# A change to a kernel

A Trainium2 kernel in raw Bass. Each change is traced through the code before it is run; then its result is given, and at the end why.

## The inputs

From the reference program:

~~~python
kernel_name = 'mk_seq_postln_d1_jaxref_r8_0fd8a5'
~~~

The reference program's inputs, by name, type and shape:

~~~text
L0_attn_x: float32 [32, 256, 128]
L0_attn_Ws: float32 [16, 128]
L0_attn_bs: float32 [16]
L0_attn_Wi: float32 [16, 128]
L0_attn_bi: float32 [16]
L0_attn_Wo: float32 [128, 16]
L0_attn_bo: float32 [128]
L0_attn_Wg: float32 [128, 128]
L0_attn_bg: float32 [128]
L0_attn_ln_w: float32 [128]
L0_attn_ln_b: float32 [128]
L0_attn_A: float32 [16, 16]
L0_ffn_gate_w: float32 [8, 128]
L0_ffn_gate_b: float32 [8]
L0_ffn_w1: float32 [8, 128, 176]
L0_ffn_b1: float32 [8, 176]
L0_ffn_w3: float32 [8, 128, 176]
L0_ffn_b3: float32 [8, 176]
L0_ffn_w2: float32 [8, 176, 128]
L0_ffn_b2: float32 [8, 128]
L0_ffn_sw1: float32 [128, 176]
L0_ffn_sb1: float32 [176]
L0_ffn_sw3: float32 [128, 176]
L0_ffn_sb3: float32 [176]
L0_ffn_sw2: float32 [176, 128]
L0_ffn_sb2: float32 [128]
~~~

## The kernel

This version passes the check below. Parts that the changes do not touch are left out, as marked.

~~~python
import concourse.bass as bass
from concourse import mybir
from contextlib import ExitStack
def rnn_gate_moe_block(nc, x, Ws, bs, Wi, bi, Wo, bo, Wg, bg, ln_w, ln_b, A,
                       gate_w, gate_b, w1, b1, w3, b3, w2, b2, sw1, sb1, sw3, sb3, sw2, sb2, out):
    fp32, bf16, int32 = mybir.dt.float32, mybir.dt.bfloat16, mybir.dt.int32
    ALU, ACT, AX = mybir.AluOpType, mybir.ActivationFunctionType, mybir.AxisListType
    B, S, D = x.shape
    N = A.shape[0]
    E, _, H = w1.shape
    P = 128
    STEPS = 16
    TOK = B * STEPS
    Q = TOK // P
    TILES = S // STEPS
    REST = H - P
    EPS = 1e-5
    FILLER, TAKEN = -2e30, -1e30
    ROUNDER = float(2 ** 23)
    EARLY = 12
    PAGE, HALF = 2 * P, 2
    PAGES = [-((E * (PAGE - 1) - 2 * TOK * EARLY) // PAGE)]
    PAGES.append((2 * TOK * TILES + E * (PAGE - 1)) // PAGE - PAGES[0])
    PHASES = (EARLY - 1, TILES - 1)
    STRIDE = TOK * TILES + PAGE
    ROW = D + 2
    DEST, GAIN = D, D + 1
    SLOTS_OUT = 2 * TOK * TILES
    W1A, W3A, WB, W2A, W2B, WIDE = 0, P, 2 * P, 3 * P, 4 * P, 5 * P
    BIAS = WB + REST
    REST3 = 64
    ONE, LARGE = 64, 64.0
    AT = dict(load=-56, in_stats=-44, in_rstd=-42, in_scale=-34, in_norm=-23, xnT=-18, xnT_out=-16, gate=-14, gate_out=-12, u=-4,
              ho=16, og=19, ogT=21, x1=23, mid_stats=25, mid_root0=26, mid_root1=27, mid_root2=28, mid_root3=29,
              mid_norm0=31, mid_norm1=33, second=34, x1T=36, x1T_out=38, logits=42, logits_out=43, shared=39)
    AT_OWN = {
        0: dict(AT, xnT=-19, xnT_out=-17, u=-10, gate=0, gate_out=2),
        1: dict(AT, in_norm=-17, xnT=-12, xnT_out=-11, u=-9, gate=-7, gate_out=-6)}
    GROUPS = [(0, 1), (2, 3), (4, 5), (6, 7), (8, 9), (10, 11), (12, 13), (14, 15)]
    ROUTE = dict(top=46, tanh=49, exp=51, score=54, best=56, take=60, choose=64, rank=73, place=75, weigh=77, count=77, table=78, scatter=77)
    ROUTE_LATE = {
        11: dict(top=46, tanh=46, exp=47, score=48, best=49, take=50, choose=51, rank=56, place=57, weigh=58, count=58, table=59, scatter=58),
        13: dict(top=46, tanh=48, exp=50, score=51, best=52, take=53, choose=54, rank=56, place=57, weigh=58, count=58, table=59, scatter=58),
        15: dict(top=43, tanh=43, exp=44, score=45, best=46, take=47, choose=48, rank=49, place=50, weigh=51, count=51, table=52, scatter=51)}
    PAD_AT, PAGES_FROM = 294, 260
    LOOK = 4
    NX, NW, NH, NY, NT, NE, NL, NG, NS, NP, NB = 10, 7, 3, 5, 5, 8, 5, 3, 3, 3, 4
    APART, FILL, AFTER, BETWEEN = 0, 3, 4, 4
    STAGES = ("T", "xT", "w3a", "w1a", "wb", "t3a", "za", "t3b", "zb", "silu", "down", "down_too", "out", "send")
    SPARSE = dict(zip(STAGES, (0, 0, 1, 2, 4, 2, 4, 8, 9, 12, 15, 16, 20, 21)))
    HOLE = dict(zip(STAGES, (0, 0, 1, 1, 2, 2, 3, 3, 4, 5, 7, 7, 9, 10)))
    BEHIND = dict(zip(STAGES, (0, 0, 1, 1, 1, 1, 1, 2, 2, 2, 4, 4, 4, 5)))
    DENSE = dict(zip(STAGES, (0, 0, 1, 1, 1, 1, 1, 1, 1, 1, 3, 3, 3, 4)))
    def at(what, k):
        return STEPS * k + AT_OWN.get(k, AT)[what]
    def routed(what, b):
        k = GROUPS[b][-1]
        return STEPS * k + ROUTE_LATE.get(k, ROUTE)[what]
    def event(what, n, after=0):
        found = [k for k in range(TILES) if at(what, k) == n - after]
        return found[0] if found else None
    def group(what, n):
        found = [b for b in range(len(GROUPS)) if routed(what, b) == n]
        return found[0] if found else None
    def group_of(k):
        return next(b for b, tiles in enumerate(GROUPS) if k in tiles)
    def closes(b):
        return GROUPS[b][-1] in PHASES
    def phase_of(b):
        return PHASES.index(GROUPS[b][-1])
    def lay_out_units():
        start = {at("shared", k): ("shared", k, 0) for k in range(TILES) if at("shared", k) < STEPS * TILES - 8}
        kept = [("shared", k, 1) for k in range(TILES)]
        kept += [("shared", k, 0) for k in range(TILES) if ("shared", k, 0) not in start.values()]
        for i, unit in enumerate(kept[:FILL]):
            start[PAGES_FROM - FILL + i] = unit
        among, behind = kept[FILL:len(kept) - AFTER], kept[len(kept) - AFTER:]
        n = PAGES_FROM
        for j in range(sum(PAGES)):
            start[n] = ("page", j, 0)
            n += 1
            if j % BETWEEN == BETWEEN - 1 and among:
                start[n] = among.pop(0)
                n += 1
        for unit in among + behind:
            start[n] = unit
            n += 1
        return [(n, *start[n]) for n in sorted(start)]
    UNITS = lay_out_units()
    UNIT_AT = {unit[0]: u for u, unit in enumerate(UNITS)}
    SHARED_UNIT = {unit[2:4]: u for u, unit in enumerate(UNITS) if unit[1] == "shared"}
    UNIT_OF_PAGE = {unit[2]: u for u, unit in enumerate(UNITS) if unit[1] == "page"}
    BASE_PAGE = [0, PAGES[0]]
    LATE = min(k for k in range(TILES) if at("x1T", k) >= STEPS * TILES)
    LATE_GROUP = min(b for b in range(len(GROUPS)) if routed("rank", b) >= STEPS * TILES)
    HELD = [(at("x1T", k), at("x1T_out", k) + 1) for k in range(LATE)]
    HELD += [(routed("rank", b), routed("place", b)) for b in range(LATE_GROUP)]
    HELD += [(routed("count", b), routed("table", b)) for b in range(LATE_GROUP) if closes(b)]
    def lay_out_stages():
        slots, pages = [], []
        for n, kind, *rest in UNITS:
            pace = SPARSE if n < STEPS * (TILES - 1) else HOLE if n < STEPS * TILES else BEHIND if n < PAGES_FROM else DENSE
            slot = {what: n + pace[what] for what in STAGES}
            if kind == "page":
                step = pace["xT"] - pace["T"]
                if slots:
                    slot["T"] = max(slot["T"], slots[-1]["xT"])
                if rest[0] >= NP:
                    slot["T"] = max(slot["T"], pages[-NP]["wb"] + 1 - step)
                while any(a < slot["T"] + step and slot["T"] < b or a == slot["T"] for a, b in HELD):
                    slot["T"] += 1
                slot["xT"] = max(slot["xT"], slot["T"] + step)
            if slots:
                old = slots[-1]
                if kind == "shared":
                    slot["T"] = slot["xT"] = old["xT"]
                slot["w3a"] = max(slot["w3a"], old["t3a"], slot["xT"] + (kind == "page"))
                slot["w3a"] = max(slot["w3a"], at("x1T_out", rest[0]) + 1) if kind == "shared" else slot["w3a"]
                slot["w1a"] = max(slot["w1a"], old["za"], slot["w3a"])
                slot["wb"] = max(slot["wb"], old["zb"])
                slot["wb"] = max(slot["wb"], slot["w1a"])
                slot["t3a"] = max(slot["t3a"], slot["w3a"])
                slot["za"] = max(slot["za"], slot["t3a"], slot["w1a"], slots[-2]["silu"] if len(slots) > 1 else 0)
                slot["t3b"] = max(slot["t3b"], slot["wb"], slot["t3a"])
                slot["zb"] = max(slot["zb"], slot["t3b"], slot["za"])
                slot["silu"] = max(slot["silu"], slot["zb"], slots[-NH]["down_too"] if len(slots) >= NH else 0)
                slot["down"] = max(slot["down"], slot["silu"] + 1, old["out"] + 1)
                slot["down_too"] = max(slot["down_too"], slot["down"])
                slot["out"] = max(slot["out"], slot["down_too"])
                slot["send"] = max(slot["send"], slot["out"] + 1)
                for what in STAGES:
                    slot[what] = max(slot[what], old[what])
            slots.append(slot)
            if kind == "page":
                pages.append(slot)
        return slots
    SLOT = lay_out_stages()
    def stage(what, n):
        return [u for u, slot in enumerate(SLOT) if slot[what] == n]
    def units_at(n, *whats):
        return [u for u, slot in enumerate(SLOT) if any(slot[what] == n for what in whats)]
    def pages_at(what, n):
        return [(u, UNITS[u][2]) for u in stage(what, n) if UNITS[u][1] == "page"]
    def page_start(j):
        return UNITS[UNIT_OF_PAGE[j]][0]
    LOAD_AT = []
    for j in range(sum(PAGES)):
        n = page_start(j) - LOOK
        if j >= NW:
            n = max(n, SLOT[UNIT_OF_PAGE[j - NW]]["down_too"])
        if j >= NX:
            n = max(n, SLOT[UNIT_OF_PAGE[j - NX]]["send"])
        LOAD_AT.append(max(n, LOAD_AT[-1]) if LOAD_AT else n)
    SUM_AT = {k: SLOT[UNIT_OF_PAGE[sum(PAGES) - 1]]["send"] + 4 + 3 * k for k in range(TILES)}
    SUM_SLOT = {n: k for k, n in SUM_AT.items()}
    def summed(n, after):
        return SUM_SLOT.get(n - after)
    BEGIN, END = -48, max(SUM_AT.values()) + 14
    def scatters(n):
        found = []
        for b, tiles in enumerate(GROUPS):
            first = routed("scatter", b)
            rate = 2 if tiles[-1] in ROUTE_LATE else 1
            if n >= first:
                found += [(b, i) for i in range(2 * Q * len(tiles)) if n == first + i // rate]
        return found
    xv = x.rearrange("b (k tq q) d -> k b tq (q d)", tq=STEPS // Q, q=Q)
    ov = out.rearrange("b (k tq q) d -> k b tq (q d)", tq=STEPS // Q, q=Q)
    with ExitStack() as ctx:
        def sb(name, shape, dt=fp32):
            return ctx.enter_context(nc.sbuf_tensor(name, shape, dt))
        def pb(name, shape=(P, TOK)):
            return ctx.enter_context(nc.psum_tensor(name, list(shape), fp32))
        def sem(name):
            return ctx.enter_context(nc.semaphore(name))
        xs = nc.dram_tensor("xs", (E * STRIDE + PAGE, ROW), fp32).ap()
        ys = nc.dram_tensor("ys", (SLOTS_OUT + PAGE, D), fp32).ap()
        packed = nc.dram_tensor("packed", (E, P, WIDE), fp32).ap()
        ident = sb("ident", [P, P])
        neghalf = sb("neghalf", [P, Q])
        primer = sb("primer", [P, Q])
        root_a, root_b = sb("root_a", [P, Q]), sb("root_b", [P, Q])
        tri_f, tri = sb("tri_f", [P, P]), sb("tri", [P, P], bf16)
        ones = sb("ones", [P, P], bf16)
        region_i, region = sb("region_i", [P, E], int32), sb("region", [P, E], bf16)
        lower = sb("lower", [1, E, E])
        at_i, at_f = sb("at_i", [1, max(PAGES)], int32), sb("at_f", [1, max(PAGES)])
        start_i, start_f = sb("start_i", [1, E], int32), sb("start_f", [1, E])
        pad = sb("pad", [P, HALF, ROW])
        wp = [sb(f"wp{i}", [P, WIDE]) for i in range(NW)]
        passed, jump = ([wp[i][0:1, 0:PAGES[0] * E].rearrange("p (j e) -> p j e", e=E), sb(f"late{i}", [1, PAGES[1], E])] for i in range(2))
        xpT = [sb(f"xpT{i}", [D, PAGE]) for i in range(NP)]
        ws_t, wi_t, wsi_t = xpT[0][0:N, 0:D], xpT[0][0:N, D:2 * D], xpT[2][0:N, 0:D]
        wo_t = sb("wo_t", [D, N])
        vrow, vcol = xpT[2][0:32, D:2 * D], sb("vcol", [P, 32])
        brow = sb("brow", [4 * (E + 1), P])
        wg_t, gw_t, a_t = xpT[1][:, 0:D], xpT[1][0:E, D:2 * D], sb("a_t", [N, N])
        wsiT, woT, wgT, aT = sb("wsiT", [D, P]), sb("woT", [P, D]), sb("wgT", [D, D]), sb("aT", [P, P])
        gwT = sb("gwT", [D, E])
        bu, bgh = sb("bu", [N, 1]), sb("bgh", [D, 1])
        gb = sb("gb", [P, E])
        bgc, lnw, lnb = (vcol[:, i:i + 1] for i in range(3))
        bsc, bic = vcol[0:N, 3:4], vcol[0:N, 4:5]
        weights = sb("weights", [P, E + 1, WIDE])
        xt = [sb(f"xt{i}", [P, Q, D]) for i in range(NT)]
        xn = sb("xn", [P, Q, D])
        xnT = [sb(f"xnT{i}", [D, TOK]) for i in range(2)]
        gth = [sb(f"gth{i}", [D, TOK]) for i in range(NG)]
        hT = [sb(f"hT{i}", [P, TOK]) for i in range(2)]
        og = sb("og", [D, TOK])
        x1r = [sb(f"x1r{i}", [P, Q, D]) for i in range(2)]
        x1 = sb("x1", [P, NE * 2 * Q, ROW])
        x1T = [[sb(f"x1T{h}_{i}", [D, PAGE]) for i in range(n)] for h, n in enumerate((NS, TILES))]
        yb = [sb(f"yb{k}", [P, Q, D]) for k in range(TILES)]
        NORMS = {"in": 2, "mid": 2, "out": 3}
        stats = {w: [sb(f"stats_{w}{i}", [P, Q, 6]) for i in range(NORMS[w])] for w in NORMS}
        mv = {w: [sb(f"mv_{w}{i}", [P, Q, 2]) for i in range(NORMS[w])] for w in NORMS}
        ve = {w: [sb(f"ve_{w}{i}", [P, Q]) for i in range(NORMS[w])] for w in NORMS}
        rstd = {w: [sb(f"rstd_{w}{i}", [P, Q]) for i in range(NORMS[w])] for w in NORMS}
        shift = {w: [sb(f"shift_{w}{i}", [P, Q]) for i in range(NORMS[w])] for w in NORMS}
        J = 2 * Q
        lg = [sb(f"lg{i}", [P, J, E]) for i in range(2)]
        row = {w: sb(f"row_{w}", [P, J]) for w in ("max", "sum", "inv")}
        ex8 = {w: sb(f"ex8_{w}", [P, J, E]) for w in ("ls", "th", "den", "rec", "r1", "r2", "ex", "sc", "wt")}
        bz, taken = sb("bz", [P, J, 2 * E]), sb("taken", [P, J, 2 * E])
        top, best = sb("top", [P, J, 8]), sb("best", [P, J, 8])
        sel = sb("sel", [P, J, E], bf16)
        new = sb("new", [P, E])
        held = [sb(f"held{i}", [P, E], bf16) for i in range(2)]
        srow, both = sb("srow", [P, J, E]), sb("both", [P, J])
        place = sb("place", [P, 2, J])
        place_i = [sb(f"place_i{i}", [P, 2, J], int32) for i in range(NB)]
        hot, won = sb("hot", [P, 2, J, E]), sb("won", [P, 2, J, E])
        count, over, whole = sb("count", [1, E]), sb("over", [1, E]), sb("whole", [1, E])
        rounded, skip = sb("rounded", [1, E]), sb("skip", [1, E])
        prod, upto = sb("prod", [1, E, E]), sb("upto", [1, E])
        expert_f, first_f = sb("expert_f", [1, max(PAGES)]), sb("first_f", [1, max(PAGES)])
        end_f = sb("end_f", [1, E])
        page_expert = [sb(f"page_expert{c}", [1, PAGES[c]], int32) for c in range(2)]
        page_first = [sb(f"page_first{c}", [1, PAGES[c]], int32) for c in range(2)]
        page_end = sb("page_end", [1, E], int32)
        short, room, done, behind = sb("short", [1, E]), sb("room", [1, E]), sb("done", [1, E + 1]), sb("behind", [1, E])
        left = sb("left", [1, E])
        xp = [sb(f"xp{i}", [P, HALF, ROW]) for i in range(NX)]
        t3a, t3b = [sb(f"t3a{i}", [P, PAGE]) for i in range(2)], [sb(f"t3b{i}", [REST, PAGE]) for i in range(2)]
        z, hid = [sb(f"z{i}", [P, 2 * PAGE]) for i in range(2)], [sb(f"hid{i}", [P, 2 * PAGE]) for i in range(NH)]
        yp = [sb(f"yp{i}", [P, HALF, D]) for i in range(NY)]
        yl = [weights[:, 0:E, :].rearrange("p e f -> p (e f)")[:, i * 2 * TOK:(i + 1) * 2 * TOK].rearrange(
            "p (q c d) -> p q c d", q=Q, c=2) for i in range(NL)]
        FOLD = 3
        ysum = [sb(f"ysum{i}", [P, Q - FOLD, D]) for i in range(2)]
        yo, yn = xt[0:4], [xt[4], xn, x1r[0]]
        pu = [pb(f"pu{i}") for i in range(2)]
        pm = pb("pm")
        pt, p1, p3, ph, py = pb("pt"), pb("p1"), pb("p3"), pb("ph"), pb("py")
        po = [pu[0], pu[1], pm, pt]
        def transposer(k):
            return pt if k < LATE else pu[k % 2]
        def ranker(b):
            return pt if b < LATE_GROUP else pu[LATE % 2]
        vectors_loaded, biases_loaded, rows_zeroed = sem("vectors_loaded"), sem("biases_loaded"), sem("rows_zeroed")
        state_weights_loaded, out_weights_loaded = sem("state_weights_loaded"), sem("out_weights_loaded")
        weights_zeroed, weights_loaded, gate_b_loaded = sem("weights_zeroed"), sem("weights_loaded"), sem("gate_b_loaded")
        biases_ready, packed_stored = sem("biases_ready"), sem("packed_stored")
        id_made, const_made, pool_step, consts_ready = sem("id_made"), sem("const_made"), sem("pool_step"), sem("consts_ready")
        setup_dve, setup_tr = sem("setup_dve"), sem("setup_tr")
        state_weights_ready, out_weights_ready = sem("state_weights_ready"), sem("out_weights_ready")
        x_loaded = [sem(f"x_loaded{i}") for i in range(NT)]
        bn_done = {w: sem(f"bn_done_{w}") for w in ("in", "mid", "out")}
        ve_ready = {w: sem(f"ve_ready_{w}") for w in ("in", "mid", "out")}
        mv_ready = {w: sem(f"mv_ready_{w}") for w in ("in", "mid", "out")}
        pool_r, root_step = {w: sem(f"pool_r_{w}") for w in ("in", "out")}, sem("root_step")
        shift_ready = {w: sem(f"shift_ready_{w}") for w in ("in", "mid", "out")}
        normed = {w: sem(f"normed_{w}") for w in ("in", "mid", "out")}
        xnT_ps, xnT_ready, gate_ps, gate_ready = sem("xnT_ps"), sem("xnT_ready"), sem("gate_ps"), sem("gate_ready")
        h_ps, h_ready, ho_ps, og_ready, ogT_ps = sem("h_ps"), sem("h_ready"), sem("ho_ps"), sem("og_ready"), sem("ogT_ps")
        v_ready, second_copied = sem("v_ready"), [sem(f"second_copied{i}") for i in range(NE)]
        half_kept = [sem(f"half_kept{i}") for i in range(NE)]
        x1T_ps, x1T_ready = sem("x1T_ps"), sem("x1T_ready")
        lg_ps, lg_ready, route_step, th_ready = sem("lg_ps"), sem("lg_ready"), sem("route_step"), sem("th_ready")
        held_ready, rank_ps, place_ready, gain_ready = sem("held_ready"), sem("rank_ps"), sem("place_ready"), sem("gain_ready")
        count_ps, table_step, table_ready = sem("count_ps"), sem("table_step"), sem("table_ready")
        dest_made, pad_made, pad_stored = sem("dest_made"), sem("pad_made"), sem("pad_stored")
        xs_scattered = [sem(f"xs_scattered{b}") for b in range(len(GROUPS))]
        xp_loaded, wp_loaded = [sem(f"xp_loaded{i}") for i in range(NX)], [sem(f"wp_loaded{i}") for i in range(NW)]
        xpT_ps, xpT_ready, w3_ps = sem("xpT_ps"), sem("xpT_ready"), sem("w3_ps")
        t3a_ready, t3b_ready = sem("t3a_ready"), sem("t3b_ready")
        za_ready, zb_ready, hid_ready, down_ps = sem("za_ready"), sem("zb_ready"), sem("hid_ready"), sem("down_ps")
        w1_ps, wb_ps = sem("w1_ps"), sem("wb_ps")
        evacuated, y_scattered = sem("evacuated"), [sem(f"y_scattered{i}") for i in range(NY)]
        yl_loaded, ysum_ready, yo_ready = [sem(f"yl_loaded{i}") for i in range(NL)], sem("ysum_ready"), sem("yo_ready")
        po_ps = sem("po_ps")
        out_stored = [sem(f"out_stored{i}") for i in range(3)]
        consts_set = sem("consts_set")
        block = ctx.enter_context(nc.Block())
        def wait(eng, s, v):
            if v > 0:
                eng.wait_ge(s, v)
        def step_cols(t):
            tq, q = divmod(t, Q)
            return slice(q * P + tq, (q + 1) * P, STEPS // Q)
        def x1_rows(k, c):
            first = (k % NE) * 2 * Q + c * Q
            return x1[:, first:first + Q, 0:D]
        def summed_rows(i, q):
            return po[i % 4][:, q * D:(q + 1) * D] if q < FOLD else yo[i % 4][:, q, :]
        def kept_of(k):
            return len(range(k, APART - 1, -NE))
        def x1T_half(k, h):
            return x1T[h][k if h else k % NS][:, :]
        def scattered(b):
            return 16 * 2 * Q * len(GROUPS[b])
        TABLE, ROOT = 14, 10
        b_of_phase = [group_of(k) for k in PHASES]
        IDLE = {-19: 12, -10: 4}
        GUESS = float(0x5f3759df)
        def page_done(j):
            return 32 * (j // NY + 1)
        @block.sync
        def _(sp):
            def one_row(v):
                return v.rearrange("(a d) -> a d", a=1)
            def load_x(k):
                if k >= NT:
                    sp.wait_ge(v_ready, k - NT + 1)
                sp.dma_start(xt[k % NT][:, :, :].rearrange("p q d -> p (q d)"), xv[k]).then_inc(x_loaded[k % NT], 16)
# ... lines 327 to 349 left out
            def pads():
                sp.wait_ge(table_ready, 2)
                for e in range(0, E, 2):
                    end = sp.value_load(page_end[0:1, e:e + 1], min_val=e * STRIDE, max_val=e * STRIDE + TOK * TILES)
                    sp.dma_start(xs[bass.ds(end, PAGE), :].rearrange("(p h) f -> p (h f)", h=HALF),
                                 pad[:, :, :].rearrange("p h f -> p (h f)")).then_inc(pad_stored, 16)
            def load_page(j, c):
                i = j - BASE_PAGE[c]
                if i == 0:
                    sp.wait_ge(table_ready, c + 1)
                    if c == 1:
                        sp.wait_ge(pad_stored, 16 * (1 + E))
                    for b in range(group_of(EARLY) if c else 0, len(GROUPS) if c else group_of(EARLY)):
                        sp.wait_ge(xs_scattered[b], scattered(b))
                if j == 0:
# ... lines 365 to 375 left out
            for n in range(BEGIN, END):
# ... lines 377 to 406 left out
                if k is not None:
                    sp.wait_ge(normed["mid"], k + 1)
                    sp.dma_start(x1_rows(k, 1), x1_rows(k, 0)).then_inc(second_copied[k % NE], 16)
                    if k >= APART:
                        sp.dma_start(yb[k][:, HALF:Q, :], x1_rows(k, 0)[:, HALF:Q, :]).then_inc(half_kept[k % NE], 16)
            for i in range(3):
                sp.wait_ge(out_stored[i], 16 * len(range(i, TILES, 3)))
        @block.gpsimd
        def _(g):
# ... lines 416 to 437 left out
            def rsqrt(w, turn):
                i = turn % NORMS[w]
                g.wait_ge(ve_ready[w], turn + 1)
                wait(g, normed[w], turn - NORMS[w] + 1)
                g.tensor_tensor(out=rstd[w][i][:, :], in0=ve[w][i][:, :], in1=neghalf[:, :], op=ALU.pow).then_inc(pool_r[w], 1)
# ... lines 443 to 455 left out
            def scatter_out(j):
                g.wait_ge(evacuated, UNIT_OF_PAGE[j] + 1)
                for h in range(HALF):
                    g.indirect_dma_start(out=ys[:, :],
                                         out_offset=bass.IndirectOffsetOnAxis(ap=xp[j % NX][:, h, DEST:DEST + 1].bitcast(int32), axis=0),
                                         in_=yp[j % NY][:, h, :], in_offset=None,
                                         bounds_check=SLOTS_OUT - 1, oob_is_err=False).then_inc(y_scattered[j % NY], 16)
# ... lines 463 to 483 left out
        def _(act):
# ... lines 485 to 489 left out
            def normalize(w, turn, src, dst, groups):
                i = turn % NORMS[w]
                act.wait_ge(shift_ready[w], turn + 1)
                for q in groups:
                    ins = nc.scalar.activation(dst[:, q, :], src(q), ACT.Identity, scale=rstd[w][i][:, q:q + 1],
                                               bias=shift[w][i][:, q:q + 1])
                if groups[-1] == Q - 1:
                    ins.then_inc(normed[w], 1)
            def pads():
                act.wait_ge(table_ready, 2)
                for e in range(1, E, 2):
                    end = act.value_load(page_end[0:1, e:e + 1], min_val=e * STRIDE, max_val=e * STRIDE + TOK * TILES)
                    act.dma_start(xs[bass.ds(end, PAGE), :].rearrange("(p h) f -> p (h f)", h=HALF),
                                  pad[:, :, :].rearrange("p h f -> p (h f)")).then_inc(pad_stored, 16)
            def bias_of(u, col, height, base=0):
                if UNITS[u][1] == "shared":
                    return weights[base:base + height, E, BIAS + col:BIAS + col + 1]
                return wp[UNITS[u][2] % NW][base:base + height, BIAS + col:BIAS + col + 1]
            def third_a(u):
                wait(act, za_ready, u - 1)
                act.wait_ge(w3_ps, u + 1)
                nc.scalar.activation(t3a[u % 2][:, :], p3[:, 0:PAGE], ACT.Identity, bias=bias_of(u, 1, P)).then_inc(t3a_ready, 1)
            def third_b(u):
                wait(act, zb_ready, u - 1)
                act.wait_ge(wb_ps, u + 1)
                nc.scalar.activation(t3b[u % 2][:, :], ph[REST3:REST3 + REST, 0:PAGE], ACT.Identity,
                                     bias=bias_of(u, 3, REST, REST3)).then_inc(t3b_ready, 1)
            def silu(u):
                wait(act, down_ps, u - NH + 1)
                act.wait_ge(za_ready, u + 1)
                act.wait_ge(zb_ready, u + 1)
                nc.scalar.activation(hid[u % NH][:, :], z[u % 2][:, :], ACT.Silu).then_inc(hid_ready, 1)
            for n in range(BEGIN, END):
# ... lines 523 to 561 left out
                if b is not None:
                    act.wait_ge(route_step, 22 * b + 2)
                    j = Q * len(GROUPS[b])
                    nc.scalar.activation(ex8["th"][:, 0:j, :], ex8["ls"][:, 0:j, :], ACT.Tanh, scale=0.125).then_inc(th_ready, 1)
                for u, j in pages_at("xT", n):
# ... lines 567 to 569 left out
                    nc.scalar.activation(xpT[j % NP][:, :], pt[:, 0:PAGE], ACT.Identity).then_inc(xpT_ready, 1)
                for u in units_at(n, "t3a", "t3b", "silu"):
                    if SLOT[u]["t3a"] == n:
                        third_a(u)
                    if SLOT[u]["t3b"] == n:
                        third_b(u)
                    if SLOT[u]["silu"] == n:
                        silu(u)
                for h in range(2):
                    k = summed(n, 7 + h)
# ... lines 580 to 586 left out
        def _(v):
            count_of = [0]
            def link(ins):
                count_of[0] += 1
                ins.then_inc(setup_dve, 1)
                v.wait_ge(setup_dve, count_of[0])
# ... lines 593 to 602 left out
            def sum_weights():
                v.wait_ge(state_weights_loaded, 16 * 4)
                link(tt(out=wsi_t[:, :], in0=ws_t[:, :], in1=wi_t[:, :], op=ALU.add))
            def state_weights():
                v.wait_ge(setup_tr, 1)
                t = p1
                link(nc.vector.tensor_copy(vcol[:, :], t[:, 320:352]))
                tt(out=bu[:, :], in0=bsc, in1=bic, op=ALU.add)
                nc.vector.tensor_scalar(out=bgh[:, :], in0=bgc, scalar1=0.5, scalar2=None, op0=ALU.mult)
                nc.vector.tensor_copy(wsiT[:, 0:N], t[:, 0:N])
                nc.vector.tensor_copy(wgT[:, :], t[:, 144:144 + D])
                nc.vector.tensor_copy(aT[0:N, 0:N], t[0:N, 272:272 + N]).then_inc(state_weights_ready, 1)
# ... lines 615 to 631 left out
            def expert_biases():
                v.wait_ge(weights_loaded, 16 * 14)
                v.wait_ge(setup_tr, 3)
                nc.vector.tensor_scalar(out=weights[ONE:ONE + 1, :, W2B:W2B + D], in0=weights[ONE:ONE + 1, :, W2B:W2B + D],
                                        scalar1=1.0 / LARGE, scalar2=None, op0=ALU.mult)
                nc.vector.tensor_copy(weights[:, :, BIAS:BIAS + 4],
                                      ph[:, 0:4 * (E + 1)].rearrange("p (r e) -> p e r", r=4)).then_inc(biases_ready, 1)
# ... lines 639 to 658 left out
            def scale(w, turn):
                i = turn % NORMS[w]
                v.wait_ge(pool_r[w], turn + 1)
                wait(v, normed[w], turn - NORMS[w] + 1)
                nc.vector.scalar_tensor_tensor(out=shift[w][i][:, :], in0=mv[w][i][:, :, 0], scalar=-1.0,
                                               in1=rstd[w][i][:, :], op0=ALU.mult, op1=ALU.mult).then_inc(shift_ready[w], 1)
# ... lines 665 to 679 left out
            def columns(b):
                return Q * len(GROUPS[b])
            def across(t):
                return t.unsqueeze(2).to_broadcast([P, t.shape[1], E])
            def chained(b, step):
                if step:
                    v.wait_ge(route_step, 22 * b + step)
            def route_top(b):
                j = columns(b)
                v.wait_ge(lg_ready, GROUPS[b][-1] + 1)
                nc.vector.tensor_reduce(out=row["max"][:, 0:j], in_=lg[b % 2][:, 0:j, :], op=ALU.max, axis=AX.X).then_inc(route_step, 1)
                chained(b, 1)
                tt(out=ex8["ls"][:, 0:j, :], in0=lg[b % 2][:, 0:j, :], in1=across(row["max"][:, 0:j]), op=ALU.subtract).then_inc(route_step, 1)
# ... lines 693 to 719 left out
            def route_best(b):
                j = columns(b)
                chained(b, 11)
                for i in range(j):
                    ins = nc.vector.max(out=top[:, i, :], in_=bz[:, i, 0:E])
                ins.then_inc(route_step, 1)
                chained(b, 12)
                nc.vector.tensor_copy(best[:, 0:j, 0:2], top[:, 0:j, 0:2]).then_inc(route_step, 1)
            def route_take(b):
                j = columns(b)
                chained(b, 13)
                for i in range(j):
                    ins = nc.vector.match_replace(out=taken[:, i, :], in_to_replace=best[:, i, :], in_values=bz[:, i, :], imm_value=TAKEN)
                ins.then_inc(route_step, 1)
# ... lines 734 to 779 left out
                def then(step):
                    v.wait_ge(table_step, TABLE * c + step)
# ... lines 782 to 835 left out
            def packed_of(u):
                return weights[:, E, :] if UNITS[u][1] == "shared" else wp[UNITS[u][2] % NW][:, :]
            def gate_a(u):
                wait(v, hid_ready, u - 1)
                v.wait_ge(t3a_ready, u + 1)
                v.wait_ge(w1_ps, u + 1)
                nc.vector.scalar_tensor_tensor(out=z[u % 2][:, 0:PAGE], in0=p1[:, 0:PAGE], scalar=packed_of(u)[:, BIAS:BIAS + 1],
                                               in1=t3a[u % 2][:, :], op0=ALU.add, op1=ALU.mult).then_inc(za_ready, 1)
            def gate_b(u):
                v.wait_ge(t3b_ready, u + 1)
                nc.vector.scalar_tensor_tensor(out=z[u % 2][0:REST, PAGE:2 * PAGE], in0=ph[0:REST, 0:PAGE],
                                               scalar=packed_of(u)[0:REST, BIAS + 2:BIAS + 3],
                                               in1=t3b[u % 2][:, :], op0=ALU.add, op1=ALU.mult).then_inc(zb_ready, 1)
            def result(u):
                v.wait_ge(down_ps, u + 1)
                y = py[:, 0:PAGE].rearrange("p (h d) -> p h d", h=HALF)
                if UNITS[u][1] == "shared":
                    k, half = UNITS[u][2:4]
                    v.wait_ge(normed["mid"], k + 1)
                    qs = slice(half * HALF, (half + 1) * HALF)
                    if half == 1 and k >= APART:
                        v.wait_ge(half_kept[k % NE], 16 * kept_of(k))
                        own = yb[k][:, qs, :]
# ... lines 859 to 867 left out
            for n in range(BEGIN, END):
# ... lines 869 to 905 left out
                for h in range(2):
                    k = event(f"mid_norm{h}", n)
                    if k is not None:
                        if k >= NE:
                            v.wait_ge(xs_scattered[group_of(k - NE)], scattered(group_of(k - NE)))
                            v.wait_ge(second_copied[k % NE], 16 * (k // NE))
                            if k - NE >= APART:
                                v.wait_ge(half_kept[k % NE], 16 * kept_of(k - NE))
                        v.wait_ge(root_step, ROOT * (k + 1))
# ... lines 915 to 965 left out
        def _(pe):
# ... lines 967 to 974 left out
            def other_weights():
                pe.wait_ge(out_weights_loaded, 16 * 3)
                nc.tensor.transpose(p3[0:N, 16:16 + D], wo_t[:, :], ident[:, :])
                nc.tensor.transpose(p3[:, 288:288 + E], gw_t[:, :], ident[0:E, 0:E]).then_inc(setup_tr, 1)
                pe.wait_ge(biases_loaded, 16 * 8)
                nc.tensor.transpose(ph[:, 0:4 * (E + 1)], brow[:, :], ident[0:4 * (E + 1), 0:4 * (E + 1)]).then_inc(setup_tr, 1)
            def four_transposes(bank, src, s):
                for q in range(Q):
                    ins = nc.tensor.transpose(bank[:, q * P:(q + 1) * P], src(q), ident[:, :])
                ins.then_inc(s, 1)
            def rank(b):
                groups = Q * len(GROUPS[b])
                pe.wait_ge(held_ready, b + 1)
                if b == 0:
# ... lines 989 to 1002 left out
            def unit_of(u):
                kind, a, g = UNITS[u][1:4]
                if kind == "shared":
                    return weights[:, E, :], x1T_half(a, g)
                return wp[a % NW][:, :], xpT[a % NP][:, :]
            def up_w3(u):
                kind, a = UNITS[u][1:3]
                w, src = unit_of(u)
                if u == 0:
                    pe.wait_ge(biases_ready, 1)
                if kind == "shared":
                    pe.wait_ge(x1T_ready, a + 1)
                else:
                    pe.wait_ge(wp_loaded[a % NW], 16 * (a // NW + 1))
                    pe.wait_ge(xpT_ready, a + 1)
                wait(pe, t3a_ready, u)
                nc.tensor.matmul(p3[:, 0:PAGE], w[:, W3A:W3A + P], src, start=True, stop=True).then_inc(w3_ps, 1)
            def up_w1(u):
                w, src = unit_of(u)
                wait(pe, za_ready, u)
                nc.tensor.matmul(p1[:, 0:PAGE], w[:, W1A:W1A + P], src, start=True, stop=True).then_inc(w1_ps, 1)
            def up_rest(u):
                w, src = unit_of(u)
                wait(pe, zb_ready, u)
                nc.tensor.matmul(ph[:, 0:PAGE], w[:, WB:WB + P], src, start=True, stop=True).then_inc(wb_ps, 1)
            def down(u, h):
                w = unit_of(u)[0]
                wait(pe, evacuated, u)
                pe.wait_ge(hid_ready, u + 1)
                o = py[:, h * D:(h + 1) * D]
                nc.tensor.matmul(o, hid[u % NH][:, h * P:(h + 1) * P], w[:, W2A:W2A + D], start=True, stop=False)
                ins = nc.tensor.matmul(o, hid[u % NH][:, PAGE + h * P:PAGE + (h + 1) * P], w[:, W2B:W2B + D], start=False, stop=True)
                if h == HALF - 1:
                    ins.then_inc(down_ps, 1)
            def first_after(what, then, k):
                return sum(at(what, i) < at(then, k) for i in range(TILES))
            def transposer_free(n):
                wait(pe, x1T_ready, sum(at("x1T", k) < n for k in range(LATE)))
                wait(pe, place_ready, sum(routed("rank", b) < n for b in range(LATE_GROUP)))
                if any(routed("count", b) < n for b in range(LATE_GROUP) if closes(b)):
                    pe.wait_ge(table_step, 1)
                wait(pe, xpT_ready, sum(slot["T"] < n for slot, unit in zip(SLOT, UNITS) if unit[1] == "page"))
            def late_bank_free(b):
                pe.wait_ge(x1T_ready, LATE + 1)
                pe.wait_ge(place_ready, b)
            def hold_clock(times):
                for _ in range(times):
                    nc.tensor.matmul(py[:, 0:PAGE], ones[:, :], ones[:, :].unsqueeze(1).to_broadcast([P, HALF, P]), start=True, stop=True)
# ... lines 1051 to 1167 left out
_INS = ["x", "Ws", "bs", "Wi", "bi", "Wo", "bo", "Wg", "bg", "ln_w", "ln_b", "A"]
_FFN = ["gate_w", "gate_b", "w1", "b1", "w3", "b3", "w2", "b2", "sw1", "sb1", "sw3", "sb3", "sw2", "sb2"]
def kernel(**inputs):
# ... lines 1171 to 1176 left out
    for name in [f"L0_attn_{n}" for n in _INS] + [f"L0_ffn_{n}" for n in _FFN]:
        a = _np.ascontiguousarray(inputs[name])
        arrays[f"in_{name}"] = a
        args.append(nc.dram_tensor(f"in_{name}", a.shape, _mybir.dt.from_np(a.dtype), kind="ExternalInput").ap())
    shape = arrays["in_L0_attn_x"].shape
    args.append(nc.dram_tensor("out", shape, _mybir.dt.float32, kind="ExternalOutput").ap())
# ... lines 1183 to 1186 left out
~~~

## The check

Each version is built for the chip and then run in the instruction-level simulator with its race detector on. The run must end, and the outputs must be finite and agree with the reference within bounds. A version can fail by a data race, a semaphore race, a deadlock, NaN or inf, wrong values, a read of memory that it has not written, or a refusal by the build. The simulator fills memory that was never written with NaN and refuses most reads of bytes that still belong to an earlier tile.

## Change 1, to the kernel above

~~~diff
--- before.py
+++ after.py
@@ -45,7 +45,7 @@
     PAD_AT, PAGES_FROM = 294, 260
     LOOK = 4
     NX, NW, NH, NY, NT, NE, NL, NG, NS, NP, NB = 10, 7, 3, 5, 5, 8, 5, 3, 3, 3, 4
-    APART, FILL, AFTER, BETWEEN = 0, 3, 4, 4
+    APART, FILL, AFTER, BETWEEN = 0, 6, 2, 4
     STAGES = ("T", "xT", "w3a", "w1a", "wb", "t3a", "za", "t3b", "zb", "silu", "down", "down_too", "out", "send")
     SPARSE = dict(zip(STAGES, (0, 0, 1, 2, 4, 2, 4, 8, 9, 12, 15, 16, 20, 21)))
     HOLE = dict(zip(STAGES, (0, 0, 1, 1, 2, 2, 3, 3, 4, 5, 7, 7, 9, 10)))
~~~

### Trace

1. The single hunk changes `FILL` 3→6 and `AFTER` 4→2. It alters `lay_out_units`, hence `UNITS`, `SLOT`, `LOAD_AT` and `SUM_AT`. No buffer, shape or wait line changes. What moves is which step of each engine's program issues each unit's stages: `t3a`, `z`, `hid`, `xpT`, banks `p1`, `p3`, `ph`, `py`, and semaphores `za_ready`, `hid_ready`, `down_ps`, `evacuated`.

2. Sizes. `GROUPS` ends at tile 15, so TILES=16. The overlay `yl` and FOLD=3 with `Q - FOLD` fit TOK=512, Q=4, E=8. `start` gets half 0 of tile k at 16k+39 while below 248, so k=0..13, the last at 247. `kept` holds (0..15, half 1), (14,0), (15,0): 18 units. The six FILL units go to 254..259, and none of those keys is taken. `among` = (6..15, half 1), ten units popped after every fourth page; `behind` = (14,0), (15,0). PAGES = 41 + 30 = 71, so all ten are popped. No unit is lost.

3. Are inputs ready for the moved units? (14,1) and (15,1) now start near 305 and 310, while `x1T_out` for tile 15 is at 278. `x1T[1]` has a buffer per tile. Own rows come from `yb[k]`, with `v.wait_ge(half_kept[k % NE], 16 * kept_of(k))`. For k=5 that is 16, and tile 13's normalisation already required it. Closed.

4. Pacing of the fill units. Step 254 and 255 are below 256, so they use HOLE; 256..259 use BEHIND. Call them a..f, and the unit at 247 y (HOLE: silu 252, down_too 254, out 256).
   - a: t3a 256, za 257, zb 258, silu 259, down 261, out 263.
   - b: t3a 257, za 258, zb 259, silu 260; down = max(262, 261, 263+1) = 264, out 264.
   - c: t3a 257, za = max(258, silu of a) = 259, silu 260, down = 264+1 = 265, out 265.
   - d: t3a 258, za 260, silu = max(259, down_too of a = 261) = 261, down 266.
   - e: t3a 259; silu = max(260, down_too of b = 264) = 264, down 267.
   - f: t3a 260; silu = max(261, down_too of c = 265) = 265, down 268.

5. Pages. Does anything delay their early stages too? LATE=14 and LATE_GROUP=6, so the HELD intervals end before 256. The `rest[0] >= NP` term starts at page 3.
   - p0: T 260, w3a 261, t3a 261.
   - p1: T 261, w3a 262, t3a 262.
   - p2: T 262, w3a = max(263, 262, 262+1) = 263, t3a 263.
   The late silu does not push t3a: its only lower bound beyond the pace is `slot["w3a"]` (plus monotonicity).

6. Does ScalarE's program order still satisfy its waits? `third_a(u)` has `wait(act, za_ready, u - 1)`: `gate_a(u-2)` must be finished. `gate_a(v)` has `wait(v, hid_ready, u - 1)`: the silu of two units before it must be finished. So `third_a(u)` needs `silu(u-4)`, and both are on ScalarE's queue.
   - e: t3a 259, silu(a) 259. Same step; `units_at` ascends in u, so a's silu is issued first. Fine.
   - f: t3a 260, silu(b) 260. Fine.
   - p0: t3a 261, silu(c) 260. Fine.
   - p1: t3a 262, silu(d) 261. Fine.
   - p2: t3a 263, silu(e) 264. Reversed.

7. Following p2. At step 263 ScalarE reaches `third_a(p2)` and waits for `gate_a(p0)`. VectorE's `gate_a(p0)` waits for `hid_ready` to cover e. The only `silu(e)` is issued by ScalarE in step 264, behind the blocked wait. The Trainium skill, in the PSUM page, gives ScalarE a strict FIFO queue, so nothing overtakes. Two engines wait on each other for ever.

8. Does the original layout pass the same test? With FILL=3, the units at 257, 258, 259 are all BEHIND: silu 259, 260, 261, down 261, 262, 263. p0 gets silu 261, p1 262, p2 263, and t3a(p2)=263 needs the silu of 258, at 260. Consistent with the passing code. The difference is a and b in HOLE pace, whose down stages (261, 264) back up behind the dense run.

9. Other places. Later `xpT` reuse would push T and partly realign t3a, but only from page 3, after the stuck point. PSUM and buffer reuse remain guarded by `wait(pe, za_ready, u)`, `wait(pe, zb_ready, u)` and `wait(pe, evacuated, u)`, so the misplacement shows as a cycle rather than as a race. `result` and `load_page` are partly left out; the cycle does not depend on them.

10. Ranking: the cycle at ScalarE step 263 holds on every schedule, because it follows from program order and two printed waits. No earlier fault was found. The forecast is a deadlock.

Verdict before the run: it deadlocks (chance of passing: 4 in 100).

### Result

The version deadlocked.

~~~text
DeadlockException: Deadlock detected!
simulate(): machine quiescent with 13 timeline(s) still parked — deadlock:
  Core 0: DVE waits for ACT, ACT waits for DVE.
  Core 0: DVE is stuck at I-7606 (EventSemaphore, just before kernel.py:842): hid_ready (Sem215) is 18 and must be >= 19. ACT I-4646 (Activation, kernel.py:521) would add 1, but comes 3 instructions after I-4641, where ACT is stuck; 84 more instructions would add to it.
  Core 0: ACT is stuck at I-4641 (EventSemaphore, just before kernel.py:511): za_ready (Sem213) is 20 and must be >= 21. DVE I-7607 (TensorScalarPtr, kernel.py:842) would add 1, but comes 1 instruction after I-7606, where DVE is stuck; 82 more instructions would add to it.
  Core 0: PL is stuck at I-2828 (EventSemaphore, just before kernel.py:453): gain_ready (Sem176) is 6 and must be >= 7. DVE I-7655 (TensorReduce, kernel.py:777) would add 1, but comes 33 instructions after I-7606, where DVE is stuck; 1 more instruction would add to it.
  Core 0: PE is stuck at I-10457 (Matmult, kernel.py:1023): za_ready (Sem213) is 20 and must be >= 21. DVE I-7607 (TensorScalarPtr, kernel.py:842) would add 1, but comes 1 instruction after I-7606, where DVE is stuck; 82 more instructions would add to it.
  Core 0: SP is stuck at I-12504 (FusedRegOps, just before kernel.py:374): down_ps (Sem216) is 16 and must be >= 21. PE I-10471 (Matmult, kernel.py:1034) would add 1, but comes 9 instructions after I-10457, where PE is stuck; 86 more instructions would add to it.
~~~

## Trying a fix

Step 7 found it: DVE waits for `hid_ready` 19, `silu` of unit 18; ACT waits for `za_ready` 21 in `third_a(22)`, ahead of that `silu`. `FILL` 6 put units 14 and 15 under `HOLE`. Pacing the whole fill run by `BEHIND` removes the backlog without retiming later pages.

~~~diff
--- before.py
+++ after.py
@@ -100,5 +100,5 @@
         slots, pages = [], []
         for n, kind, *rest in UNITS:
-            pace = SPARSE if n < STEPS * (TILES - 1) else HOLE if n < STEPS * TILES else BEHIND if n < PAGES_FROM else DENSE
+            pace = SPARSE if n < STEPS * (TILES - 1) else HOLE if n < min(STEPS * TILES, PAGES_FROM - FILL) else BEHIND if n < PAGES_FROM else DENSE
             slot = {what: n + pace[what] for what in STAGES}
             if kind == "page":
~~~

The six fill units get `silu` at 256 to 261 and `down` at 258 to 263, so `third_a(22)` at 263 follows unit 18's `silu` at 260. From unit 17 on, the opening matches the passing layout. The new risk is step 255, where fill stages on three engines meet the last recurrence step, whose issue order is left out. The shorter tail of two shared units is a smaller risk. Chance of passing: 88 in 100.

The patched version passed the check.

The run confirms that the layout now builds an order that ends with right outputs; the patched version was not run on a chip. It cures the fault, giving up the `HOLE` spacing of the units at 254 and 255. "Without retiming later pages" is false: page 0's `silu` moves from 266 to 261. The step 255 risk rested on left-out lines. `slot["t3a"]` still lacks a bound on `slots[-4]["silu"]`.

## Why change 1 failed

Composed, `wait(act, za_ready, u - 1)` and `wait(v, hid_ready, u - 1)` require `third_a(u)` after `silu(u-4)` on ACT's queue. `lay_out_stages` has no such bound; before the change only its numbers protected these lines. Even spacing through the fill run restores that margin. A chip would hang too (not run): the Trainium skill gives ScalarE and VectorE strict FIFO queues.

The trace in hindsight. The forecast of a deadlock was right. Steps 4 to 7 decided it: `t3a` of p2 at 263 against `silu(e)` at 264. The message confirms the units and their order on ACT; it does not print the steps. Step 8 named the change of pace inside the fill run, which the patched version moves ahead of that run.

The pushed `T` of step 9 comes well after the stuck point: with the late fill units, page 7 is the first whose bound, 269, passes its own start, 268.

The result settles that no race or earlier fault stops the run first. `result` and `load_page`, partly left out, did not matter to the cycle.

To carry over. When a constant moves units in a hand-laid software pipeline, recompute each unit's issue step at the change of pace. Compose the cross-engine waits into same-queue requirements (here `third_a(u)` after `silu(u-4)`) and check that the layout meets each of them, by a bound or by its numbers.
